# A change to a kernel

A Trainium2 kernel in raw Bass. Each change is traced through the code before it is run; then its result is given, and at the end why.

## The inputs

From the reference program:

~~~python
kernel_name = 'mk_gnn_ffn_d2_gnn_r8_db3a78'
~~~

The reference program's inputs, by name, type and shape:

~~~text
x: float32 [1250, 512]
src: int32 [20000]
dst: int32 [20000]
edge_attr_2: float32 [20000, 2]
L0_gnn_Wl: float32 [3, 512, 512]
L0_gnn_bl: float32 [3, 512]
L0_gnn_Wr: float32 [3, 512, 512]
L0_gnn_br: float32 [3, 512]
L0_gnn_We: float32 [3, 2, 512]
L0_gnn_att: float32 [3, 512]
L0_gnn_b_out: float32 [3, 512]
L0_gnn_gamma: float32 [3, 512]
L0_gnn_beta: float32 [3, 512]
L0_ffn_router_w: float32 [8, 512]
L0_ffn_w_gate: float32 [8, 512, 1024]
L0_ffn_w_up: float32 [8, 512, 1024]
L0_ffn_w_down: float32 [8, 1024, 512]
L1_gnn_W1: float32 [512, 1024]
L1_gnn_a_src1: float32 [4, 256]
L1_gnn_a_dst1: float32 [4, 256]
L1_gnn_b1: float32 [1024]
L1_gnn_W2: float32 [1024, 1024]
L1_gnn_a_src2: float32 [4, 256]
L1_gnn_a_dst2: float32 [4, 256]
L1_gnn_b2: float32 [1024]
L1_gnn_Wfc: float32 [1024, 512]
L1_gnn_bfc: float32 [512]
L1_ffn_Wr: float32 [512, 8]
L1_ffn_br: float32 [8]
L1_ffn_W1: float32 [8, 512, 256]
L1_ffn_b1: float32 [8, 256]
L1_ffn_W2: float32 [8, 256, 512]
L1_ffn_b2: float32 [8, 512]
~~~

## The kernel

This version passes the check below. Parts that the changes do not touch are left out, as marked.

~~~python
import numpy as np
import concourse.bass as bass
from concourse import mybir
from concourse.alu_op_type import AluOpType as ALU
from contextlib import ExitStack, contextmanager
F32, BF16, I32, U32 = mybir.dt.float32, mybir.dt.bfloat16, mybir.dt.int32, mybir.dt.uint32
ACT = mybir.ActivationFunctionType
AX = mybir.AxisListType
P = 128
N, E, D = 1250, 20000, 512
NT = -(-N // P)
LAST = N - (NT - 1) * P
KC = D // P
EP, EK = 125, 160
SUP = 2 * P
NSUP = (E + NT * (SUP - 1)) // SUP
TILES = 2 * NSUP
COLS = TILES + NT
UN = 8
STEPS = TILES // UN
GT = 16
GROUPS = TILES // GT
HALVES = 2 * STEPS
XW = D + 4
H, C = 4, 256
HC = H * C
HW = H * (C + 1)
# ... lines 28 to 31 left out
PICKS = 2 * NT
CHUNKS = [(0, 512), (512, 512), (1024, NT * P - 1024)]
BIG = 2.0 ** 100
SLOPE = 0.2
EPS = 1e-5
ADDS = NT + TILES * 3 // 4
assert TILES % UN == 0 and KC == 4
AT_ADP, AT_MAX0, AT_MAX1 = 7 * 512, 6 * 512, 7 * 512
IDENT, IOTA, TRI, ONES = 0, P, 2 * P, 3 * P
SUPI, GI, XI, BSEL, QSEL = 4 * P, 4 * P + NSUP, 4 * P + NSUP + NT, 4 * P + NSUP + NT + 8, 4 * P + NSUP + NT + 11
TOK = QSEL + 4
CFW = TOK + NT
SEL = 4 * P
SEL0 = SEL + UN * H
CBW = SEL0 + GT
# ... lines 47 to 73 left out
    def __init__(self, engine, sem):
        self.engine, self.sem, self.n, self.loop_at, self.per = engine, sem, 0, None, 0
    def step(self, instruction):
        instruction.then_inc(self.sem, 1)
        self.n += 1
    def settle(self):
        at = self.n if self.loop_at is None else self.loop_at * self.per + self.n
        self.engine.wait_ge(self.sem, at)
    def all_but(self, last):
        self.engine.wait_ge(self.sem, self.n - last)
    @contextmanager
    def loop(self, i, count, per):
        first = self.n
        self.loop_at, self.per = i, per
        yield
        assert self.n == first + per, (self.n - first, per)
        self.loop_at, self.n = None, first + count * per
def build(nc, a, out, stop=99):
    ctx = ExitStack()
    with ctx:
        def sb(name, shape, dtype=F32):
            return ctx.enter_context(nc.sbuf_tensor(name, shape, dtype))
        def sem(name):
            return ctx.enter_context(nc.semaphore(name))
        def dram(name, shape, dtype=F32):
            return nc.dram_tensor(name, shape, dtype).ap()
# ... lines 100 to 106 left out
        X = sb("X", [P, NT, D])
        RA = sb("RA", [P, NT * (XW + D)])
        RT = sb("RT", [P, 10 * 1280])
        RW = sb("RW", [P, 8192])
        RO = sb("RO", [P, TILES * P], BF16)
        RB = sb("RB", [P, 4 * 512])
# ... lines 113 to 124 left out
        PS = ctx.enter_context(nc.psum_tensor("PS", [P, 8 * 512], F32))
        def bank(b, w=512, k=1):
            return PS[:, b * 512:b * 512 + w]
# ... lines 128 to 131 left out
        hx4 = RA[:, 0:NT * HW].rearrange("p (n h c) -> p n h c", h=H, c=C + 1)
# ... lines 133 to 137 left out
        ident, iota, tri, ones = (cf[:, o:o + P] for o in (IDENT, IOTA, TRI, ONES))
# ... lines 139 to 141 left out
        def carve(region, n):
            v = region[:, at[0]:at[0] + n]
            at[0] += n
            return v
        GE = NT * EK
# ... lines 147 to 196 left out
        wring1 = RW[:, 1536:1536 + UN * H * P].rearrange("p (t h d) -> p t h d", t=UN, h=H)
# ... lines 198 to 232 left out
        dw = RB[:, 384:384 + 208]
# ... lines 234 to 264 left out
        s_tab = sem("s_tab")
# ... lines 266 to 275 left out
        s_slotA = sem("s_slotA")
        s_apass = sem("s_apass")
        s_nidx = sem("s_nidx")
        s_z = sem("s_z")
        s_zd = sem("s_zd")
        s_st = sem("s_st")
        s_L = sem("s_L")
        s_mx = sem("s_mx")
        s_mr = sem("s_mr")
        s_m3 = sem("s_m3")
        s_md = sem("s_md")
        s_we = sem("s_we")
        s_ex = sem("s_ex")
        s_ai = sem("s_ai")
        s_wb = sem("s_wb")
        s_wa = sem("s_wa")
        s_pb = sem("s_pb")
        s_ac = sem("s_ac")
        s_ad3 = sem("s_ad3")
        s_adp = sem("s_adp")
        s_h2 = sem("s_h2")
        s_lp = sem("s_lp")
        s_lt = sem("s_lt")
        s_ltc = sem("s_ltc")
        s_fc = sem("s_fc")
        s_fcd = sem("s_fcd")
# ... lines 302 to 327 left out
        s_ct = sem("s_ct")
        s_ctc = sem("s_ctc")
# ... lines 330 to 334 left out
        def finish(sp):
            sp.wait_ge(s_out, 1)
            sp.dma_start(out[0:(NT - 1) * P, :].rearrange("(n p) d -> p n d", p=P), X[:, 0:NT - 1, :]).then_inc(s_out, 16)
            sp.dma_start(out[(NT - 1) * P:N, :], X[0:LAST, NT - 1, :]).then_inc(s_out, 16)
            sp.wait_ge(s_out, 33)
        @block.sync
        def _(sp):
# ... lines 342 to 351 left out
            def store_rows(table, rows, before):
                for n in (0, NT // 2):
                    sp.wait_ge(s_rows, before + n + NT // 2)
                    sp.dma_start(table[n * P:(n + NT // 2) * P].rearrange("(n p) d -> p n d", p=P),
                                 rows[:, n:n + NT // 2, :]).then_inc(s_tab, 16)
            for k in range(3):
                if k:
                    sp.wait_ge(s_ac, 2 * HALVES * k + 2)
                sp.dma_start(Wl, a["L0_gnn_Wl"][k].rearrange("(c p) d -> p c d", p=P)).then_inc(s_w, 16)
                sp.dma_start(Wr, a["L0_gnn_Wr"][k].rearrange("(c p) d -> p c d", p=P)).then_inc(s_w, 16)
# ... lines 362 to 372 left out
                if k == 0:
                    sp.wait_ge(s_esp, 1)
                    sp.wait_ge(s_bt, HALVES + 2)
                sp.wait_ge(s_ev, NT * (k + 1))
                for to, c in ((we0, 0), (we1, 1)):
# ... lines 378 to 393 left out
            def load_gate_up(t, u):
                e = sp.value_load(eidx[0:1, bass.ds(t, 1)], min_val=0, max_val=E0 - 1)
                sp.dma_start(wg[u], a["L0_ffn_w_gate"][bass.ds(e, 1)].rearrange("e (c p) d -> p (e c) d", p=P)).then_inc(s_wgu[u], 16)
                sp.dma_start(wu[u], a["L0_ffn_w_up"][bass.ds(e, 1)].rearrange("e (c p) d -> p (e c) d", p=P)).then_inc(s_wgu[u], 16)
                return e
            def load_down(e, u):
                sp.dma_start(wd[u], a["L0_ffn_w_down"][bass.ds(e, 1)].rearrange("e (c p) d -> p (e c) d", p=P)).then_inc(s_wdn[u], 16)
            def super_tile0(t, u, more):
                if more:
                    sp.wait_ge(s_gu, t * HB0 + HB0)
                    e = load_gate_up(t + 2, u)
                    sp.wait_ge(s_y, t * 2 + 4)
                    load_down(e, u)
                sp.wait_ge(s_ya, t * 2 + 4)
                sp.dma_start(y_d[bass.ds(t * SUP, SUP), :].rearrange("(j p) d -> p j d", p=P), yst).then_inc(s_yst, 16)
# ... lines 409 to 421 left out
            for k in range(2):
# ... lines 423 to 426 left out
                else:
                    sp.wait_ge(s_ac, 2 * HALVES * 4 + 2)
                    sp.dma_start(W2, a["L1_gnn_W2"].rearrange("(c p) d -> p c d", p=P)).then_inc(s_w, 16)
                sp.wait_ge(s_h, NT * 5)
# ... lines 431 to 437 left out
                store_rows(hx_d[k], hx, NT * (3 + k))
            sp.wait_ge(s_ac, 2 * HALVES * 5 + 2)
            sp.dma_start(Wfc, a["L1_gnn_Wfc"].rearrange("(c p) d -> p c d", p=P)).then_inc(s_w, 16)
            if stop <= 5:
# ... lines 442 to 447 left out
            def experts1(i, again):
                for u in range(2):
                    if again:
                        sp.wait_ge(s_yy, i * (2 * NT) + u * NT)
                    sp.dma_start(we1v[u], a["L1_ffn_W1"][bass.ds(i * 2 + u, 1)].rearrange("e (c p) d -> p (e c) d", p=P)).then_inc(s_we1[u], 16)
                    sp.dma_start(we2v[u], a["L1_ffn_W2"][bass.ds(i * 2 + u, 1)].rearrange("e (c p) d -> p (e c) d", p=P)).then_inc(s_we1[u], 16)
# ... lines 454 to 458 left out
        def _(pool):
# ... lines 460 to 478 left out
            pool.sem_inc(s_pb, 4)
            def gathers(nth, sums, table, ring):
                count = (STEPS + 1) * (2 * nth + sums) + SUPS0 * (nth > 2)
                def indices(step, u):
                    src = slots[:, bass.ds(step * UN, UN), 0:1].bitcast(I32)
                    pool.tensor_copy(idxr[:, UN * u:UN * u + UN], src.rearrange("p t c -> p (t c)")).then_inc(s_idx, 1)
# ... lines 485 to 487 left out
                with pool.Fori(0, STEPS // 2) as i:
                    for u in range(2):
                        pool.wait_ge(s_idx, i * 2 + count + u + 1)
                        for q in range(4):
                            pool.wait_ge(s_pb if sums else s_slotA, i * 8 + NSUP * nth + 4 * u + q + 1)
                            pool.sem_inc(s_pass, 1)
                            if q == 3:
# ... lines 495 to 500 left out
            for k in range(3):
                pool.wait_ge(s_bias, 64 * (k + 1))
                for n in range(NT):
                    pool.wait_ge(s_tpc, NT * k + n + 1)
                    pool.tensor_tensor(hin[:, n, :], hin[:, n, :], bout, ALU.add).then_inc(s_bo, 1)
                pool.wait_ge(s_tab, 32 * (k + 1))
                pool.wait_ge(s_proj, NT * (k + 1))
                pool.wait_ge(s_slots, 16)
# ... lines 509 to 521 left out
            def tokens_of(t, u):
                pool.wait_ge(s_xt, t + 1)
                pool.sem_inc(s_pass, 1)
                pool.tensor_copy(idxr[:, 2 * u:2 * u + 2], tokens[:, bass.ds(t * 2, 2)]).then_inc(s_idx, 1)
                pool.wait_ge(s_idx, t + 6 * (STEPS + 1) + 1)
                pool.sem_inc(s_pass, 1)
                for j in (2 * u, 2 * u + 1):
                    pool.indirect_dma_start(xg[:, j, :], None, h_d,
                                            bass.IndirectOffsetOnAxis(ap=idxr[:, j:j + 1], axis=0)).then_inc(s_xg[u], 16)
# ... lines 531 to 539 left out
            if stop <= 4:
                return
            for k in range(2):
                pool.wait_ge(s_als, 16 * (k + 1))
                pool.wait_ge(s_proj, NT * (4 + k))
                gathers(3 + k, 0, als_d[k], asr[:, :, :])
                pool.wait_ge(s_slotA, NSUP * (4 + k) + 4)
                pool.wait_ge(s_tab, 32 * (4 + k))
                gathers(3 + k, 1, hx_d[k], ring1)
        @block.scalar
        def _(act):
            def root(k):
                act.wait_ge(s_var, k + 1)
                act.activation(std[:, :], mv[:, :, 1], ACT.Sqrt).then_inc(s_std, 1)
            def keep_transposed(g0, parts):
                for g in range(g0, g0 + parts * NT):
                    n, c = (g - g0) // parts, 4 * ((g - g0) % parts)
                    act.wait_ge(s_tp, g + 1)
                    act.copy(xT[:, c:c + 4, n * P:n * P + P],
                             bank(6 + g % 2).rearrange("p (c t) -> p c t", c=4)).then_inc(s_tpc, 1)
            def weights(nth, w, scaled):
                act.wait_ge(s_we, (STEPS + 1) * nth + 1)
                act.activation(w[:, TILES:COLS, :], w[:, TILES:COLS, :], ACT.Exp).then_inc(s_ex, 1)
                with act.Fori(0, STEPS) as i:
                    act.wait_ge(s_we, i + (STEPS + 1) * nth + 2)
                    act.activation(w[:, bass.ds(i * UN, UN), :], w[:, bass.ds(i * UN, UN), :], ACT.Exp).then_inc(s_ex, 1)
                    if scaled:
                        act.wait_ge(s_ex, i + (STEPS + 1) * nth + 2)
                        for h in range(2):
                            act.wait_ge(s_wb, i * 2 + HALVES * nth + h + 1)
                            act.sem_inc(s_apass, 1)
                            for u in range(4 * h, 4 * h + 4):
                                for hd in (H - 2, H - 1):
                                    last = act.activation(wring1[:, u, hd, :], wring1[:, u, H - 1, :], ACT.Copy,
                                                          scale=w[:, bass.ds(i * UN + u, 1), hd:hd + 1].rearrange("p t c -> p (t c)"))
                            last.then_inc(s_wa, 1)
            root(0)
            for k in range(3):
                keep_transposed(NT * k, 1)
                if k == 0:
                    with act.Fori(0, STEPS) as i:
                        for h in range(2):
                            act.wait_ge(s_bt, i * 2 + h + 3)
                            act.sem_inc(s_apass, 1)
                            tb = bank(h, 320).bitcast(BF16)
                            act.copy(Oht[:, bass.ds((i * 2 + h) * 512, 512)], tb[:, 0:512])
                            act.copy(eaT[:, bass.ds((i * 2 + h) * P, P)], tb[:, 512:640])
                            act.copy(RT[:, bass.ds((i * 2 + h) * 64, 64)], bank(2 + h, 64)).then_inc(s_btc, 1)
                    act.wait_ge(s_est, 1)
                    act.copy(eaTs, bank(2, 192).bitcast(BF16)).then_inc(s_esc, 1)
                with act.Fori(0, GROUPS) as g:
                    act.wait_ge(s_lt, g + GROUPS * k + 1)
                    act.copy(lpT0[0:3 * GT, :], bank(6, P)[0:3 * GT, :]).then_inc(s_ltc, 1)
                weights(k, Wt.unsqueeze(2), False)
                root(k + 1)
            if stop <= 3:
                return
            root(4)
            keep_transposed(3 * NT, 1)
            act.wait_ge(s_re, 1)
            act.activation(sm[:, 30:40], sm[:, 20:30], ACT.Exp).then_inc(s_rx, 1)
            def keep_tokens(t, u):
                act.wait_ge(s_xt, t + 3)
                for j in range(2):
                    act.copy(xgT[:, u, :, j * P:j * P + P], bank(6 + j).rearrange("p (c t) -> p c t", c=KC)).then_inc(s_xc, 1)
            def gates(t):
                for b in range(HB0):
                    act.wait_ge(s_gu, t * HB0 + b + 1)
                    act.wait_ge(s_ht, t * HB0 + b + 1)
                    act.activation(sg[:, b % 2, :], bank(2 * (b % 2), SUP), ACT.Silu).then_inc(s_sg, 1)
# ... lines 610 to 619 left out
            for k in range(2):
                for n in range(NT):
                    act.wait_ge(s_proj, NT * (3 + k) + n + 1)
                    act.copy(hx4[:, n, :, 0:C], PS[:, 1024 * (n % 2):1024 * (n % 2) + HC].rearrange("p (h c) -> p h c", h=H)).then_inc(s_h2, 1)
                with act.Fori(0, STEPS) as i:
                    act.wait_ge(s_lt, i + STEPS * k + 3 * GROUPS + 1)
# ... lines 626 to 635 left out
        def _(pe):
            mmul = nc.tensor.matmul
            def hin_block(n, c):
                return hin[:, n, c * P:c * P + P]
            def hx_block(n, c):
                return hx4[:, n, c // 2, c % 2 * P:c % 2 * P + P]
            def transposed(g0, parts, q, src):
                for g in range(g0, g0 + parts * NT):
                    n, c = (g - g0) // parts, 4 * ((g - g0) % parts)
                    pe.wait_ge(s_h, NT * q + n + 1)
                    if g >= 2:
                        pe.wait_ge(s_tpc, g - 1)
                    for j in range(4):
                        last = nc.tensor.transpose(bank(6 + g % 2)[:, j * P:j * P + P],
                                                   src(n, c + j), ident)
                    last.then_inc(s_tp, 1)
            def at_edges(i, parts, heads, to, done):
                w = 3 * heads
                for u in range(UN):
                    last = mmul(PS[:, to + u * w:to + u * w + w], Oht[:, bass.ds((i * UN + u) * P, P)],
                                parts[:, bass.ds((i * 4 + u // 2) * w, w)], start=True, stop=True)
                last.then_inc(done, 1)
            def maxima_at(i, nth, parts, heads, to):
                pe.wait_ge(s_we, i + (STEPS + 1) * nth + 1)
                at_edges(i, parts, heads, to, s_md)
            def mask(b, i, h):
                mmul(b, bigid, Oht[:, bass.ds((i * 2 + h) * 512, 512)], start=True, stop=False)
                mmul(b, negbig, onesb.unsqueeze(1).to_broadcast([P, 4, P]), start=False, stop=False)
            def masked_heads(k):
                rows = 3 * UN * H
                def transpose_parts(i, more):
                    pe.wait_ge(s_lp, i + STEPS * k + 4)
                    nc.tensor.transpose(bank(6, 64).bitcast(BF16)[0:rows, :], lp[:, 0:rows], identb).then_inc(s_lt, 1)
                    if more:
                        at_edges(i + 1, parts1, H, AT_ADP, s_adp)
                def heads_of(i):
                    for h in range(2):
                        for hd in range(H):
                            m = h * H + hd
                            pe.wait_ge(s_mr, i * (2 * H) + HALVES * (3 + H * k) + m - 1)
                            b = bank(m % 4)
                            mask(b, i, h)
                            if m == 0:
                                pe.wait_ge(s_ltc, i + STEPS * k + 3 * GROUPS + 1)
                            for j in range(4):
                                c = SEL + (4 * h + j) * H + hd
                                last = mmul(b[:, j * P:j * P + P], cb[0:rows, c:c + 1].to_broadcast([rows, P]), lpT[0:rows, :],
                                            start=False, stop=(j == 3))
                            last.then_inc(s_mx, 1)
                at_edges(0, parts1, H, AT_ADP, s_adp)
                transpose_parts(0, True)
                with pe.Fori(0, STEPS - 2) as i:
                    heads_of(i)
                    transpose_parts(i + 1, True)
                heads_of(STEPS - 2)
                transpose_parts(STEPS - 1, False)
                heads_of(STEPS - 1)
            def masked(k):
                rows = 3 * GT
                def transpose_group(g):
                    mmul(bank(6, P)[0:rows, :], lp0[:, bass.ds(g * rows, rows)], identb, start=True, stop=True).then_inc(s_lt, 1)
                def group(g):
                    for m in range(GT // 4):
                        pe.wait_ge(s_mr, g * (GT // 4) + HALVES * k + m + 1)
                        b = bank(4 + m % 2)
                        mask(b, g * 2 + m // 2, m % 2)
                        if m == 0:
                            pe.wait_ge(s_ltc, g + GROUPS * k + 1)
                        for j in range(4):
                            c = SEL0 + 4 * m + j
                            last = mmul(b[:, j * P:j * P + P], cb[0:rows, c:c + 1].to_broadcast([rows, P]), lpT0[0:rows, :],
                                        start=False, stop=(j == 3))
                        last.then_inc(s_mx, 1)
                pe.wait_ge(s_lp, k + 1)
                transpose_group(0)
                with pe.Fori(0, GROUPS - 1) as g:
                    group(g)
                    transpose_group(g + 1)
                group(GROUPS - 1)
            pe.wait_ge(s_const, 32)
            pe.wait_ge(s_tot, 1)
            mmul(bank(0, NT), tri[0:EP, 0:P], sm[0:EP, 0:NT], start=True, stop=True)
            mmul(bank(1, NT), ones[0:EP, :], sm[0:EP, 0:NT], start=True, stop=True).then_inc(s_pref, 1)
            pe.wait_ge(s_route, 1)
            pe.wait_ge(s_nidx, 1)
            pe.sem_inc(s_mr, 2)
            pe.sem_inc(s_ac, 2)
            for k in range(3):
                transposed(NT * k, 1, k, hin_block)
                pe.wait_ge(s_w, 32 * (k + 1))
                for n in range(NT):
                    pe.wait_ge(s_tpc, NT * k + n + 1)
                    if n >= 2:
                        pe.wait_ge(s_ev, NT * k + n - 1)
                    for side, w in enumerate((Wl, Wr)):
                        for c in range(KC):
                            last = mmul(bank(2 * (n % 2) + side), xT[:, c, n * P:n * P + P], w[:, c, :],
                                        start=(c == 0), stop=(c == KC - 1))
                    last.then_inc(s_proj, 1)
                if k == 0:
                    pe.wait_ge(s_ev, NT)
                    pe.sem_inc(s_btc, 2)
                    pe.sem_inc(s_bt, 2)
                    with pe.Fori(0, STEPS) as i:
                        for h in range(2):
                            pe.wait_ge(s_oh, i * 2 + h + 1)
# ... lines 742 to 751 left out
                            last.then_inc(s_bt, 1)
                    pe.wait_ge(s_btc, HALVES + 2)
                    pe.wait_ge(s_esp, 1)
                    for j in range(3):
# ... lines 756 to 793 left out
                def sums(i, more):
                    if more:
                        maxima_at(i + 1, k, parts0, 1, AT_MAX0)
                    for h in range(2):
                        pe.wait_ge(s_wb, i * 2 + HALVES * k + h + 1)
                        for q in range(2):
                            pe.wait_ge(s_g[2 * h + q], i * 32 + 32 * (STEPS * (2 * k + 1) + 1))
                            pe.wait_ge(s_ac, i * 4 + 2 * HALVES * k + 2 * h + q + 1)
                            for j in range(2):
                                u = 4 * h + 2 * q + j
# ... lines 804 to 813 left out
            def router(q):
                for n in range(NT):
                    pe.wait_ge(s_tpc, q + n + 1)
                    for c in range(KC):
                        last = mmul(bank(4)[:, 8 * n:8 * n + 8], xT[:, c, n * P:n * P + P], rw[:, c, :],
                                    start=(c == 0), stop=(c == KC - 1))
                last.then_inc(s_rt, 1)
# ... lines 821 to 830 left out
            def transpose_tokens(t, u, fill):
                pe.wait_ge(s_xg[u], fill * 32)
                for j in range(2):
                    for c in range(KC):
                        last = nc.tensor.transpose(bank(6 + j)[:, c * P:c * P + P], xg[:, 2 * u + j, c * P:c * P + P], ident)
                last.then_inc(s_xt, 1)
# ... lines 837 to 864 left out
            for k in range(2):
# ... lines 866 to 881 left out
                def head_sums(i, more):
                    for h in range(2):
                        pe.wait_ge(s_wa, i * 2 + HALVES * k + h + 1)
                        for q in range(2):
                            pe.wait_ge(s_g[2 * h + q], i * 32 + 32 * (STEPS * (7 + 2 * k) + 1))
                            pe.wait_ge(s_ac, i * 4 + 2 * HALVES * (3 + k) + 2 * h + q + 1)
                            ahead = more and h == 0 and q == 1
                            if ahead:
                                maxima_at(i + 1, 3 + k, parts1, H, AT_MAX1)
                            for hd in range(H):
                                if ahead and hd == H - 1:
                                    pe.wait_ge(s_we, i + (STEPS + 1) * (3 + k) + 3)
                                for j in range(2):
                                    u = 4 * h + 2 * q + j
                                    last = mmul(bank(4 * q + hd, C + 1), wring1[:, u, hd, :],
                                                ring1[:, u, (C + 1) * hd:(C + 1) * hd + C + 1], start=(j == 0), stop=(j == 1))
                            last.then_inc(s_pb, 1)
                with pe.Fori(0, STEPS - 1) as i:
                    head_sums(i, True)
                head_sums(STEPS - 1, False)
# ... lines 902 to 905 left out
                if n >= 2:
                    pe.wait_ge(s_fcd, n - 1)
                for c in range(8):
                    last = mmul(bank(n % 2), xT[:, c, n * P:n * P + P], Wfc[:, c, :], start=(c == 0), stop=(c == 7))
                last.then_inc(s_fc, 1)
            if stop <= 5:
                return
            transposed(9 * NT, 1, 7, hin_block)
            pe.wait_ge(s_rwl, 16 * 5)
            router(9 * NT)
            pe.wait_ge(s_dw, 2)
            for n in range(NT):
                if n >= 2:
                    pe.wait_ge(s_ctc, n - 1)
                nc.tensor.transpose(bank(6 + n % 2)[:, 0:P], dw[:, 8 * n:8 * n + P], ident).then_inc(s_ct, 1)
                pe.wait_ge(s_ctc, n + 1)
                if n >= 2:
                    pe.wait_ge(s_cbd, n - 1)
                mmul(bank(4 + n % 2), cwT[:, n % 2, :], b2p, start=True, stop=True).then_inc(s_cb, 1)
            pe.wait_ge(s_cbd, NT)
            pe.sem_inc(s_hd, 2)
            pe.sem_inc(s_yd, 2)
            pe.sem_inc(s_yy, NT)
            with pe.Fori(0, E1 // 2) as i:
                for u in range(2):
                    pe.wait_ge(s_we1[u], i * 32 + 32)
                    for b in range(6):
# ... lines 933 to 946 left out
        def _(dve):
            v = nc.vector
            S = Steps(dve, s_dve)
            do, settle = S.step, S.settle
            def norm_stats(src):
                for n in range(NT):
                    do(v.bn_stats(st[:, n, :], src[:, n, :]))
                settle()
                for n in range(NT):
                    do(v.bn_aggr(mv[:, n, :], st[:, n, :]))
                settle()
                v.tensor_scalar(mv[:, :, 1], mv[:, :, 1], EPS, None, ALU.add).then_inc(s_var, 1)
            def root_back(k):
                dve.wait_ge(s_std, k + 1)
                do(v.reciprocal(rstd[:, :], std[:, :]))
                settle()
            def layer_norm(k):
                norm_stats(X)
                root_back(k)
                for n in range(NT):
                    v.tensor_scalar(hin[:, n, :], X[:, n, :], mv[:, n, 0:1], rstd[:, n:n + 1],
                                    ALU.subtract, ALU.mult).then_inc(s_h, 1)
            def split(dst3, src, rest):
                do(v.tensor_copy(dst3[0], src))
                settle()
                do(v.tensor_tensor(rest, src, dst3[0], ALU.subtract))
                settle()
                do(v.tensor_copy(dst3[1], rest))
                settle()
                do(v.tensor_tensor(dst3[2], rest, dst3[1], ALU.subtract))
                settle()
# ... lines 978 to 1047 left out
            def ring_logits(k):
# ... lines 1049 to 1057 left out
                with dve.Fori(0, STEPS) as i:
                    for h in range(2):
                        done = i * UN + COLS * k + NT + 4 * h
                        added = i * 6 + ADDS * k + NT + 3 * h
                        def add(j, used):
                            dve.wait_ge(s_z, done + j + 1)
                            dve.wait_ge(s_st, used)
                            v.tensor_tensor(zr[:, (h + j) % 2, :], bank(j), ring0[:, 4 * h + j, 0:D], ALU.add).then_inc(s_zd, 1)
                        def logit(j, z):
                            v.scalar_tensor_tensor(zr[:, (h + j) % 2, :] if j < 3 else junk, z, 0.0, att, ALU.max, ALU.mult,
                                                   accum_out=Rt[:, bass.ds(i * UN + 4 * h + j, 1)]).then_inc(s_st, 1)
                        def rows_used(pair):
                            u = 4 * h + 2 * pair
                            v.tensor_copy(Lal[:, bass.ds(i * UN + u, 2)], ring0[:, u:u + 2, D]).then_inc(s_slotA, 1)
# ... lines 1072 to 1085 left out
                        rows_used(1)
            def maxima(i, at, heads, first, banks):
                for h in range(2):
                    for hd in range(heads):
                        kk = h * heads + hd
                        dve.wait_ge(s_mx, i * (2 * heads) + at + kk + 3)
                        v.tensor_reduce(Mx[:, hd, bass.ds(i * 4 + 2 * h, 2)],
                                        bank(first + kk % banks).rearrange("p (s t) -> p s t", s=2), AX.X, ALU.max).then_inc(s_mr, 1)
            def to_supers(tmp, values, parts, whole, heads, done):
                w = whole.rearrange("p (s h) -> p s h", h=heads)
                for hd in range(heads):
                    do(v.tensor_tensor(tmp, values[:, :, hd:hd + 1].to_broadcast([P, NT, NSUP]), gneg[:, :, :], ALU.add))
                    settle()
                    do(v.tensor_reduce(w[:, :, hd], tmp.rearrange("p n s -> p s n"), AX.X, ALU.max))
                    settle()
                of = parts.rearrange("p (s h b) -> p s h b", h=heads, b=3)
                split([of[:, :, :, b] for b in range(3)], w, w)
                v.tensor_copy(sm[:, 0:1], sm[:, 1:2]).then_inc(done, 1)
            def at_edge(to, heads):
                return PS[:, to:to + UN * 3 * heads].rearrange("p (t h b) -> p t h b", h=heads, b=3)
            def exponents(i, nth, to, logits, w):
                at = bass.ds(i * UN, UN)
                dve.wait_ge(s_md, i + STEPS * nth + 1)
                do(v.tensor_reduce(w[:, at, :], at_edge(to, w.shape[2]), AX.X, ALU.add))
                settle()
                do(v.tensor_tensor(w[:, at, :], logits[:, at, :], w[:, at, :], ALU.subtract))
                settle()
                v.tensor_scalar(w[:, at, :], w[:, at, :], 0.0, None, ALU.min).then_inc(s_we, 1)
            def node_maxima(tmp, parts, whole, own, heads):
                for hd in range(heads):
                    do(v.tensor_tensor(tmp, Mx[:, hd, :].unsqueeze(1).to_broadcast([P, NT, NSUP]), gneg[:, :, :], ALU.add))
                    settle()
                    do(v.tensor_reduce(mm[:, :, hd], tmp, AX.X, ALU.max))
                    settle()
                do(v.tensor_tensor(mm[:, :, 0:heads], mm[:, :, 0:heads], own, ALU.max))
                settle()
                to_supers(tmp, mm, parts, whole, heads, s_m3)
            for k in range(3):
# ... lines 1124 to 1136 left out
                if k == 0:
# ... lines 1138 to 1144 left out
                    with dve.Fori(0, STEPS) as i:
                        for h in range(2):
# ... lines 1147 to 1149 left out
                            v.tensor_copy(ohr[:, h, 4, :], epf.bitcast(BF16)[:, bass.ds((i * 2 + h) * P, P)]).then_inc(s_oh, 1)
                    dve.wait_ge(s_btc, HALVES + 2)
                    for c in range(2):
                        whole = easum[:, :, 9 * c]
# ... lines 1154 to 1190 left out
                dve.wait_ge(s_st, COLS * (k + 1))
                dve.wait_ge(s_slotA, NSUP * (k + 1) + 4)
                do(v.scalar_tensor_tensor(Rt, Rt, 1.0 - SLOPE, Lal[:, :], ALU.mult, ALU.add))
                settle()
                do(v.scalar_tensor_tensor(Rt, slots[:, :, 2], sm[:, 92:93], Rt, ALU.mult, ALU.add))
                settle()
                v.scalar_tensor_tensor(Rt, slots[:, :, 3], sm[:, 93:94], Rt, ALU.mult, ALU.add).then_inc(s_L, 1)
                dve.wait_ge(s_L, k + 1)
                group = lambda r: r.rearrange("p (g j) -> p g j", j=GT)
                of = lp0.rearrange("p (g b j) -> p g b j", b=3, j=GT)
                split([of[:, :, b, :] for b in range(3)], group(Rt[:, 0:TILES]), group(lrest0))
                v.tensor_copy(sm[:, 0:1], sm[:, 1:2]).then_inc(s_lp, 1)
                with dve.Fori(0, STEPS) as i:
                    maxima(i, HALVES * k, 1, 4, 2)
                dve.wait_ge(s_mr, HALVES * (k + 1) + 2)
                dve.wait_ge(s_L, k + 1)
                node_maxima(tmp880, parts0, whole0, Rt[:, TILES:COLS].unsqueeze(2), 1)
                v.tensor_tensor(Wt[:, TILES:COLS], Rt[:, TILES:COLS], mm[:, :, 0], ALU.subtract).then_inc(s_we, 1)
                R3, W3 = Rt.unsqueeze(2), Wt.unsqueeze(2)
                exponents(0, k, AT_MAX0, R3, W3)
                dve.wait_ge(s_ex, (STEPS + 1) * k + 1)
                dve.wait_ge(s_tab, 32 * (k + 1))
                for n in range(NT):
                    do(v.tensor_scalar(xlx[:, n, 0:D + 2], xlx[:, n, 0:D + 2], Wt[:, TILES + n:TILES + n + 1], None, ALU.mult))
                settle()
                def weigh(i, h):
                    t = i * UN + 4 * h
                    dve.wait_ge(s_ex, i + (STEPS + 1) * k + 2)
                    for j in range(4):
                        last = v.tensor_scalar(wring[:, 4 * h + j, :], iota, slots[:, bass.ds(t + j, 1), 1:2].rearrange("p t c -> p (t c)"),
                                               Wt[:, bass.ds(t + j, 1)], ALU.is_equal, ALU.mult)
                    last.then_inc(s_wb, 1)
                for h in range(2):
                    weigh(0, h)
                def add_sums(i, more):
                    if more:
                        exponents(i + 1, k, AT_MAX0, R3, W3)
                    for h in range(2):
                        for q in range(2):
                            s = 2 * h + q
                            n = dve.value_load(nidx[0:1, bass.ds(i * 4 + s, 1)], min_val=0, max_val=NT - 1)
                            sums = RA[:, bass.ds(n * XW, D + 2)]
                            dve.wait_ge(s_pb, i * 4 + 2 * HALVES * k + s + 5)
                            dve.wait_ge(s_ac, i * 4 + 2 * HALVES * k + s + 2)
                            v.tensor_tensor(sums, sums, PS[:, 1024 * q:1024 * q + D + 2], ALU.add).then_inc(s_ac, 1)
                        if more:
# ... lines 1237 to 1239 left out
                add_sums(STEPS - 1, False)
                dve.wait_ge(s_ac, 2 * HALVES * (k + 1) + 2)
                do(v.tensor_scalar(sm[:, 0:NT], xlx[:, :, D + 1], 1e-16, None, ALU.add))
                settle()
# ... lines 1244 to 1273 left out
            def two_best(count):
                for n in range(NT):
                    do(v.max(v8[:, n, :], lg[:, n, :]))
                settle()
                for n in range(NT):
                    do(v.max_index(i8[:, n, :], v8[:, n, :], lg[:, n, :]))
                settle()
                do(v.tensor_copy(i8f, i8))
                settle()
            def place(first, second):
                eight = cf[:, XI:XI + 8].unsqueeze(1).to_broadcast([P, NT, 8])
                for to, c, val in ((dwv, 0, first), (dw2, 1, second)):
                    do(v.tensor_tensor(to, eight, i8f[:, :, c:c + 1].to_broadcast([P, NT, 8]), ALU.is_equal))
                    settle()
                    do(v.tensor_tensor(to, to, val.to_broadcast([P, NT, 8]), ALU.mult))
                    settle()
                v.tensor_tensor(dwv, dwv, dw2, ALU.add).then_inc(s_dw, 1)
# ... lines 1291 to 1349 left out
            def hidden_and_out(t):
                for b in range(HB0):
                    dve.wait_ge(s_sg, t * HB0 + b + 1)
                    if b == 0:
                        dve.wait_ge(s_y, t * 2 + 2)
                    v.tensor_tensor(hidden[:, b, :], sg[:, b % 2, :], bank(2 * (b % 2) + 1, SUP), ALU.mult).then_inc(s_ht, 1)
                dve.wait_ge(s_yst, t * 16 + 16)
                for j in range(2):
                    dve.wait_ge(s_y, t * 2 + j + 3)
                    v.tensor_copy(yst[:, j, :], bank(4 + j)).then_inc(s_ya, 1)
# ... lines 1360 to 1374 left out
            for k in range(2):
# ... lines 1376 to 1407 left out
                    do(v.tensor_tensor(rest, e8, parts[0], ALU.subtract))
                    settle()
                    do(v.tensor_copy(parts[1], rest))
                    settle()
                    v.tensor_tensor(parts[2], rest, parts[1], ALU.subtract).then_inc(s_lp, 1)
                edge_logits(0)
                with dve.Fori(0, STEPS - 1) as i, S.loop(i, STEPS - 1, 5):
                    dve.wait_ge(s_lt, i + STEPS * k + 3 * GROUPS + 1)
                    edge_logits(i + 1)
                    maxima(i, HALVES * (3 + H * k), H, 0, 4)
                maxima(STEPS - 1, HALVES * (3 + H * k), H, 0, 4)
                dve.wait_ge(s_lp, STEPS * (k + 1) + 3)
                dve.wait_ge(s_mr, HALVES * (3 + H * (k + 1)) + 2)
                node_maxima(tmp1, parts1, whole1, Et[:, TILES:COLS, :], H)
                v.tensor_tensor(Ew[:, TILES:COLS, :], Et[:, TILES:COLS, :], mm[:, :, :], ALU.subtract).then_inc(s_we, 1)
                exponents(0, 3 + k, AT_MAX1, Et, Ew)
                dve.wait_ge(s_ex, (STEPS + 1) * (3 + k) + 1)
                dve.wait_ge(s_tab, 32 * (4 + k))
                for n in range(NT):
                    for hd in range(H):
                        do(v.tensor_scalar(hx4[:, n, hd, :], hx4[:, n, hd, :],
                                           Ew[:, TILES + n, hd:hd + 1], None, ALU.mult))
                settle()
                def weigh1(i, h):
                    t = i * UN + 4 * h
                    dve.wait_ge(s_ex, i + (STEPS + 1) * (3 + k) + 2)
                    for j in range(4):
                        node = slots[:, bass.ds(t + j, 1), 1:2].rearrange("p t c -> p (t c)")
                        v.tensor_scalar(wring1[:, 4 * h + j, H - 1, :], iota, node, None, ALU.is_equal)
                        for hd in range(H - 2):
                            last = v.tensor_scalar(wring1[:, 4 * h + j, hd, :], iota,
                                                   slots[:, bass.ds(t + j, 1), 1:2].rearrange("p t c -> p (t c)"),
                                                   Ew[:, bass.ds(t + j, 1), hd:hd + 1].rearrange("p t c -> p (t c)"), ALU.is_equal, ALU.mult)
                    last.then_inc(s_wb, 1)
                for h in range(2):
                    weigh1(0, h)
                def add_head_sums(i, more):
                    for h in range(2):
                        for q in range(2):
                            if more and h == 0 and q == 0:
                                exponents(i + 1, 3 + k, AT_MAX1, Et, Ew)
                            s = 2 * h + q
                            n = dve.value_load(nidx[0:1, bass.ds(i * 4 + s, 1)], min_val=0, max_val=NT - 1)
                            sums = RA[:, bass.ds(n * HW, HW)].rearrange("p (h c) -> p h c", h=H)
                            dve.wait_ge(s_pb, i * 4 + 2 * HALVES * (3 + k) + s + 5)
                            dve.wait_ge(s_ac, i * 4 + 2 * HALVES * (3 + k) + s + 2)
                            v.tensor_tensor(sums, sums, PS[:, 2048 * q:2048 * q + 2048].rearrange("p (h c) -> p h c", h=H)[:, :, 0:C + 1],
                                            ALU.add).then_inc(s_ac, 1)
                        if more:
                            weigh1(i + 1, h)
                with dve.Fori(0, STEPS - 1) as i, S.loop(i, STEPS - 1, 2):
                    add_head_sums(i, True)
                add_head_sums(STEPS - 1, False)
                dve.wait_ge(s_ac, 2 * HALVES * (4 + k) + 2)
                do(v.reciprocal(mm[:, :, :], hx4[:, :, :, C]))
                settle()
                for n in range(NT):
                    for hd in range(H):
                        do(v.scalar_tensor_tensor(hx4[:, n, hd, 0:C], hx4[:, n, hd, 0:C], mm[:, n, hd:hd + 1],
                                                  gb[:, C * hd:C * hd + C], ALU.mult, ALU.add))
                    if n:
                        S.all_but(H)
                        v.tensor_scalar(hx4[:, n - 1, :, 0:C], hx4[:, n - 1, :, 0:C], 0.0, None, ALU.max).then_inc(s_h, 1)
                settle()
                v.tensor_scalar(hx4[:, NT - 1, :, 0:C], hx4[:, NT - 1, :, 0:C], 0.0, None, ALU.max).then_inc(s_h, 1)
            for n in range(NT):
                dve.wait_ge(s_fc, n + 1)
# ... lines 1475 to 1500 left out
            for n in range(NT):
                dve.wait_ge(s_ct, n + 1)
                v.tensor_copy(cwT[:, n % 2, :], bank(6 + n % 2, P)).then_inc(s_ctc, 1)
                dve.wait_ge(s_cb, n + 1)
                v.tensor_tensor(X[:, n, :], X[:, n, :], bank(4 + n % 2), ALU.add).then_inc(s_cbd, 1)
# ... lines 1506 to 1519 left out
def attr_parts(v, do, settle, to, slots, rest, n):
    for c in range(2):
        src = slots[:, :, 2 + c]
        for a in range(3):
            cols = [to[:, :, c * 9 + a * 3 + b] for b in range(3)]
            for col in cols:
                do(v.tensor_copy(col, src))
            settle()
            if a < 2:
                do(v.tensor_tensor(rest, src, cols[0], ALU.subtract))
                settle()
                src = rest
_SHAPED = ("x", "src", "dst", "edge_attr_2", "L0_gnn_Wl", "L0_gnn_bl", "L0_gnn_Wr", "L0_gnn_br", "L0_gnn_We", "L0_gnn_att",
# ... lines 1533 to 1535 left out
def kernel(**inputs):
# ... lines 1537 to 1557 left out
    a = {k: nc.dram_tensor(f"in_{k}", v.shape, mybir.dt.from_np(v.dtype), kind="ExternalInput").ap() for k, v in arrays.items()}
    out = nc.dram_tensor("out", (N, D), F32, kind="ExternalOutput").ap()
# ... lines 1560 to 1563 left out
~~~

## The check

Each version is built for the chip and then run in the instruction-level simulator with its race detector on. The run must end, and the outputs must be finite and agree with the reference within bounds. A version can fail by a data race, a semaphore race, a deadlock, NaN or inf, wrong values, a read of memory that it has not written, or a refusal by the build. The simulator fills memory that was never written with NaN and refuses most reads of bytes that still belong to an earlier tile.

## Change 1, to the kernel above

~~~diff
--- before.py
+++ after.py
@@ -286,7 +286,7 @@
         s_md = sem("s_md")
         s_we = sem("s_we")
         s_ex = sem("s_ex")
-        s_ai = sem("s_ai")
+        s_self = sem("s_self")
         s_wb = sem("s_wb")
         s_wa = sem("s_wa")
         s_pb = sem("s_pb")
@@ -560,19 +560,34 @@
             def weights(nth, w, scaled):
                 act.wait_ge(s_we, (STEPS + 1) * nth + 1)
                 act.activation(w[:, TILES:COLS, :], w[:, TILES:COLS, :], ACT.Exp).then_inc(s_ex, 1)
-                with act.Fori(0, STEPS) as i:
+                def exponentials(i):
                     act.wait_ge(s_we, i + (STEPS + 1) * nth + 2)
                     act.activation(w[:, bass.ds(i * UN, UN), :], w[:, bass.ds(i * UN, UN), :], ACT.Exp).then_inc(s_ex, 1)
-                    if scaled:
-                        act.wait_ge(s_ex, i + (STEPS + 1) * nth + 2)
-                        for h in range(2):
-                            act.wait_ge(s_wb, i * 2 + HALVES * nth + h + 1)
-                            act.sem_inc(s_apass, 1)
-                            for u in range(4 * h, 4 * h + 4):
-                                for hd in (H - 2, H - 1):
-                                    last = act.activation(wring1[:, u, hd, :], wring1[:, u, H - 1, :], ACT.Copy,
-                                                          scale=w[:, bass.ds(i * UN + u, 1), hd:hd + 1].rearrange("p t c -> p (t c)"))
-                            last.then_inc(s_wa, 1)
+                def scale(i):
+                    act.wait_ge(s_ex, i + (STEPS + 1) * nth + 2)
+                    for h in range(2):
+                        act.wait_ge(s_wb, i * 2 + HALVES * nth + h + 1)
+                        act.sem_inc(s_apass, 1)
+                        for u in range(4 * h, 4 * h + 4):
+                            for hd in (H - 2, H - 1):
+                                last = act.activation(wring1[:, u, hd, :], wring1[:, u, H - 1, :], ACT.Copy,
+                                                      scale=w[:, bass.ds(i * UN + u, 1), hd:hd + 1].rearrange("p t c -> p (t c)"))
+                        last.then_inc(s_wa, 1)
+                if not scaled:
+                    with act.Fori(0, STEPS) as i:
+                        exponentials(i)
+                    return
+                exponentials(0)
+                act.wait_ge(s_ex, (STEPS + 1) * nth + 1)
+                act.wait_ge(s_tab, 32 * (1 + nth))
+                for n in range(NT):
+                    for hd in (H - 2, H - 1):
+                        last = act.activation(hx4[:, n, hd, :], hx4[:, n, hd, :], ACT.Copy, scale=w[:, TILES + n, hd:hd + 1])
+                last.then_inc(s_self, 1)
+                scale(0)
+                with act.Fori(1, STEPS) as i:
+                    exponentials(i)
+                    scale(i)
             root(0)
             for k in range(3):
                 keep_transposed(NT * k, 1)
@@ -672,7 +687,7 @@
                     for h in range(2):
                         for hd in range(H):
                             m = h * H + hd
-                            pe.wait_ge(s_mr, i * (2 * H) + HALVES * (3 + H * k) + m - 1)
+                            pe.wait_ge(s_mr, i * (2 * H) + HALVES * (3 + H * k) + m + 1)
                             b = bank(m % 4)
                             mask(b, i, h)
                             if m == 0:
@@ -697,7 +712,7 @@
                 def group(g):
                     for m in range(GT // 4):
                         pe.wait_ge(s_mr, g * (GT // 4) + HALVES * k + m + 1)
-                        b = bank(4 + m % 2)
+                        b = bank(m)
                         mask(b, g * 2 + m // 2, m % 2)
                         if m == 0:
                             pe.wait_ge(s_ltc, g + GROUPS * k + 1)
@@ -718,7 +733,7 @@
             mmul(bank(1, NT), ones[0:EP, :], sm[0:EP, 0:NT], start=True, stop=True).then_inc(s_pref, 1)
             pe.wait_ge(s_route, 1)
             pe.wait_ge(s_nidx, 1)
-            pe.sem_inc(s_mr, 2)
+            pe.sem_inc(s_mr, 4)
             pe.sem_inc(s_ac, 2)
             for k in range(3):
                 transposed(NT * k, 1, k, hin_block)
@@ -915,9 +930,11 @@
             router(9 * NT)
             pe.wait_ge(s_dw, 2)
             for n in range(NT):
-                if n >= 2:
-                    pe.wait_ge(s_ctc, n - 1)
-                nc.tensor.transpose(bank(6 + n % 2)[:, 0:P], dw[:, 8 * n:8 * n + P], ident).then_inc(s_ct, 1)
+                for m in ((0, 1) if n == 0 else (n + 1,)):
+                    if m >= 2:
+                        pe.wait_ge(s_ctc, m - 1)
+                    if m < NT:
+                        nc.tensor.transpose(bank(6 + m % 2)[:, 0:P], dw[:, 8 * m:8 * m + P], ident).then_inc(s_ct, 1)
                 pe.wait_ge(s_ctc, n + 1)
                 if n >= 2:
                     pe.wait_ge(s_cbd, n - 1)
@@ -1200,9 +1217,10 @@
                 of = lp0.rearrange("p (g b j) -> p g b j", b=3, j=GT)
                 split([of[:, :, b, :] for b in range(3)], group(Rt[:, 0:TILES]), group(lrest0))
                 v.tensor_copy(sm[:, 0:1], sm[:, 1:2]).then_inc(s_lp, 1)
-                with dve.Fori(0, STEPS) as i:
-                    maxima(i, HALVES * k, 1, 4, 2)
-                dve.wait_ge(s_mr, HALVES * (k + 1) + 2)
+                with dve.Fori(0, STEPS // 2) as i:
+                    for u in range(2):
+                        maxima(i * 2 + u, HALVES * k, 1, 2 * u, 2)
+                dve.wait_ge(s_mr, HALVES * (k + 1) + 4)
                 dve.wait_ge(s_L, k + 1)
                 node_maxima(tmp880, parts0, whole0, Rt[:, TILES:COLS].unsqueeze(2), 1)
                 v.tensor_tensor(Wt[:, TILES:COLS], Rt[:, TILES:COLS], mm[:, :, 0], ALU.subtract).then_inc(s_we, 1)
@@ -1417,14 +1435,14 @@
                     maxima(i, HALVES * (3 + H * k), H, 0, 4)
                 maxima(STEPS - 1, HALVES * (3 + H * k), H, 0, 4)
                 dve.wait_ge(s_lp, STEPS * (k + 1) + 3)
-                dve.wait_ge(s_mr, HALVES * (3 + H * (k + 1)) + 2)
+                dve.wait_ge(s_mr, HALVES * (3 + H * (k + 1)) + 4)
                 node_maxima(tmp1, parts1, whole1, Et[:, TILES:COLS, :], H)
                 v.tensor_tensor(Ew[:, TILES:COLS, :], Et[:, TILES:COLS, :], mm[:, :, :], ALU.subtract).then_inc(s_we, 1)
                 exponents(0, 3 + k, AT_MAX1, Et, Ew)
                 dve.wait_ge(s_ex, (STEPS + 1) * (3 + k) + 1)
                 dve.wait_ge(s_tab, 32 * (4 + k))
                 for n in range(NT):
-                    for hd in range(H):
+                    for hd in range(H - 2):
                         do(v.tensor_scalar(hx4[:, n, hd, :], hx4[:, n, hd, :],
                                            Ew[:, TILES + n, hd:hd + 1], None, ALU.mult))
                 settle()
@@ -1441,6 +1459,7 @@
                     last.then_inc(s_wb, 1)
                 for h in range(2):
                     weigh1(0, h)
+                dve.wait_ge(s_self, k + 1)
                 def add_head_sums(i, more):
                     for h in range(2):
                         for q in range(2):
~~~

### Trace

1. Hunks in order.
 - `s_ai` becomes `s_self`.
 - ACT `weights`: split into `exponentials` and `scale`; trip 0 is peeled. New in-place scaling of `hx4` heads 2 and 3, with waits on `s_ex` and `s_tab` and one increment of `s_self`. The loop becomes `Fori(1, STEPS)`.
 - PE `heads_of`: the `s_mr` wait goes from `m - 1` to `m + 1`.
 - PE `group`: bank `4 + m % 2` becomes `bank(m)`, banks 0 to 3.
 - PE: the initial `sem_inc(s_mr, 2)` becomes 4.
 - PE combine tail: transposes of `dw` run one ahead in banks 6 and 7.
 - DVE layer 0 maxima: two steps per trip, `first = 2 * u`, closing wait +4.
 - DVE layer 1: closing wait +4, self scaling only for heads 0 and 1, new `wait_ge(s_self, k + 1)`.

2. Constants: NSUP = 22550 // 256 = 88, TILES = 176, STEPS = 22, GROUPS = 11, HALVES = 44, NT = 10. STEPS is even, so `STEPS // 2` = 11 trips cover all 22 steps.

3. Rename. No printed line uses `s_ai` apart from its creation. Left-out ACT lines cannot be checked; nothing printed depends on the name.

4. Layer 0 banks. Product G = 4g + m goes to bank m. DVE trip i, u, h reads `bank(2 * u + h)` for G = 4i + 2u + h, whose bank is G mod 4 = 2u + h. Trip 0: G 0,1,2,3 in banks 0,1,2,3. Trip 5: G 20 to 23, again 0 to 3. Trip 10: G 40 to 43. They agree. `s_mx` wait with step 2i + u is (2i + u)·2 + at + h + 3, the old formula at the same step, so its constant is untouched. `Mx` columns reach 21·4 + 2 + 2 = 88 = NSUP.

5. Layer 0 reuse. `wait_ge(s_mr, g*4 + HALVES*k + m + 1)` with 4 initial credits requires G − 3 reductions, that is G − 4 finished, exactly the previous occupant of the bank. For G = 0 the wait is 1 ≤ 4. For k = 1, G = 44 requires 45, so 41 reductions, all of which the previous pass made. No overwrite and no stall.

6. Does any earlier reader still hold banks 0 to 3 when `masked(k)` begins? Projections use banks 0 to 3, the k = 0 tables are copied from banks 0 to 3, and `ring_logits` reads `bank(j)`. PE first does `pe.wait_ge(s_lp, k + 1)`. DVE makes that increment after `dve.wait_ge(s_st, COLS * (k + 1))`, and each `logit` follows the `add` that read the bank. So the last bank reads precede `s_lp`. ACT's table copies precede PE's `wait_ge(s_btc, HALVES + 2)`. The `eaTs` copy of bank 2 comes from left-out PE work; printed ACT order places it before the `s_lt` copies, and each `group` waits on `s_ltc` only after its first mask. With a pure ACT argument bank 0 and 1 would be free but bank 2 would be written at m = 2, after the m = 0 wait on `s_ltc`; ACT made that increment after `eaTs`. Closed.

7. Does a later writer hit banks 0 to 3 before the maxima are read? `add_sums` and its PE partner use `PS[:, 1024*q : 1024*q + D + 2]`, banks 0 to 3. Previously the maxima lay in banks 4 and 5, so this is a new overlap. PE `sums`, before it writes these banks, executes `pe.wait_ge(s_wb, i*2 + HALVES*k + h + 1)`. DVE produces `s_wb` in `weigh`, after `dve.wait_ge(s_mr, HALVES * (k + 1) + 4)`: 4 + 44(k+1) is every reduction. At i = 0 the maxima_at work uses AT_MAX0 = bank 6. The lines between are partly left out; the printed accesses are ordered.

8. Within `masked`, PE writes one of banks 0 to 3 while DVE reads another, and ACT copies bank 6. The Trainium skill states that two engines collide only in the same bank and quadrant, so these may overlap.

9. Layer 1 credits. `heads_of`, product g = 8i + base + m: the old requirement was g − 1 with 2 credits, g − 3 reductions; the new one is g + 1 with 4, again g − 3. The closing wait 44·(3 + 4(k+1)) + 4 is the full count: k = 0 gives 312 = 4 + 132 + 176. Equivalent.

10. ACT self scaling, who wrote the operands? `w[:, TILES:COLS]` is exponentiated by ACT with `s_ex` reaching 23·nth + 1; `act.wait_ge(s_ex, (STEPS + 1) * nth + 1)` covers it. `exponentials(0)` adds another, but the Trainium skill gives ScalarE a strict FIFO, so the first increment is the earlier one; DVE already waits on this value with the same second activation possible. `scale(0)` waits for +2.

11. `hx4` hazards. SP's store reads all of `hx`; ACT waits `s_tab ≥ 32*(1 + nth)`, for nth = 3 + k that is 32·(4 + k), 128 and 160, the same values as DVE's own wait and a full count of all DMAs so far. That store follows `s_rows`, so the denominator column C is filled. DVE's earlier reads of `hx4` for logits precede `s_we` on which ACT waited. DVE now writes heads 0, 1; ACT heads 2, 3: disjoint.

12. Next reader: `add_head_sums` updates all heads of a node by dynamic `n`. `dve.wait_ge(s_self, k + 1)` stands before its loop; `s_self` gets one increment per k on the last of 20 activations, strict FIFO. k = 0 needs 1, k = 1 needs 2. The same wait protects `Ew[:, TILES:COLS]`, rewritten by DVE for k = 1.

13. Cycle check at the start of pass k. DVE: `exponents(0)`, own scaling, `weigh1(0, h)` needing `s_ex` +2, then `s_self`. ACT: `exponentials(0)` needs `s_we` +2 (already given), `s_tab` from SP, then `s_self`, then `scale(0)` needing `s_wb`. PE `head_sums(0)` needs `s_wa` from `scale(0)`; its `s_we` +3 wait comes from `exponents(1)`, whose `s_md` PE issues first. No loop. ACT trips 1 to 21 use the old formulas, i = 21 ending at `s_ex` 23·nth + 23.

14. Operands: input `[P, 257]`, scale `w[:, TILES + n, hd:hd+1]` is `[P, 1]` in SBUF; the ScalarE allows a per-partition pointer scale. `bass.ds` with a plain zero is already used in `weigh1(0, h)`. `S` counts fewer `do` calls by itself, outside any `S.loop`.

15. Combine tail. n = 0: transposes 0 and 1 into banks 6, 7; wait `s_ctc` ≥ 1; matmul to bank 4. n = 1: wait `s_ctc` ≥ 1, transpose 2 into bank 6, wait `s_ctc` ≥ 2. n = 5: wait `s_ctc` ≥ 5, transpose 6 into bank 6 after copy 4, wait 6. n = 9: m = 10 is skipped; total 10. `dw` end at m = 9 is 200 ≤ 208. Bank 7 at n = 0: the router waited for all of `s_tpc`, so ACT has left it. DVE overwrites `cwT[:, n % 2]` only after `s_cb ≥ n`, so matmul n − 2 is done. DVE copy 1 needs `s_ct` ≥ 2 and `s_cb` ≥ 1, both issued earlier: no deadlock.

16. Weighing: no printed fault. The riskiest access is the layer 0 maxima in banks 0 to 3, shared with ring logits and sums; `s_lp` closes the front and `s_wb` after the full `s_mr` wait closes the back. Second is ACT's write of `hx4`, closed by `s_tab` and `s_self`. Remaining doubt is in left-out lines. The forecast is a pass.

Verdict before the run: it passes the check (chance of passing: 86 in 100).

### Result

The version passed the check.

## Why change 1 passed

A near version failed with a data race:

~~~text
RaceCondition: Single-core race (core 0)
READ(RW) without proper synchronization with prior op WRITE(RW) which is Activation instruction #495, but this READ is only synchronized with Activation instructions through #494.
Prior Instruction I-2447 : ACT Activation wait:S[s_we]>=70 out=[dt.float32@RW_set+1472:[[8192, 128], [1, 40]]] in=[dt.float32@RW_set+1472:[[8192, 128], [1, 40]], 0, 1, 0] func=ActivationFunctionType.Exp  update:S[s_ex]++1
Current Instruction I-2451 : ACT Activation wait:S[s_tab]>=128 out=[dt.float32@RA_set+514:[[10280, 128], [1, 257]]] in=[dt.float32@RA_set+514:[[10280, 128], [1, 257]], 0, dt.float32@RW_set+1474:[[8192, 128], [1, 1]], 0] func=ActivationFunctionType.Copy 
~~~

From that version to this one:

~~~diff
--- before.py
+++ after.py
@@ -579,4 +579,5 @@
                     return
                 exponentials(0)
+                act.wait_ge(s_ex, (STEPS + 1) * nth + 1)
                 act.wait_ge(s_tab, 32 * (1 + nth))
                 for n in range(NT):
~~~

The place most easily broken is the new ACT self scaling of `hx4`. It uses `scale=w[:, TILES + n, hd:hd + 1]`, and ACT itself writes those columns with an `Exp` two activations earlier, in program order. Sharing the engine does not order the read: the near version, without a wait on `s_ex`, failed exactly there.

Its message names the pair. I-2447 is the `Exp` over the 40 floats at RW_set+1472, waiting on `s_we` >= 70. I-2451 is the `Copy` on RA_set+514 (head 2 of node 0), whose scale lies at RW_set+1474 inside those 40 floats. It waited only on `s_tab` >= 128.

The one added line, `act.wait_ge(s_ex, (STEPS + 1) * nth + 1)`, requires 23 * 3 + 1 = 70 for nth = 3, which is the count once the self `Exp` has incremented `s_ex`. The next `Exp`, from `exponentials(0)`, would make it 71. The Trainium skill's PSUM page says the ScalarE queue is strict FIFO, so 70 means the self `Exp` is done.

`s_tab` orders the table store before the write of `hx4`. `dve.wait_ge(s_self, k + 1)` orders the write before `add_head_sums`. That this same-engine read of a just-written operand needs synchronization comes from the message; the Trainium skill's VectorE page reports a stale read, with no semaphore between, of a ScalarE accumulator output used as the next `scale`.

On a chip. No chip run of this version is shown, and a pass in the simulator leaves that open.

The trace in hindsight. No step's conclusion is shown false. One clause of step 6 is too wide: `ADDS = NT + TILES * 3 // 4` counts three adds for every four tiles, so not each `logit` follows an `add`; the lines for the fourth tile are left out. Step 10 decided it: it identified who writes the scale columns and quoted the `s_ex` wait that covers them, with 23·nth + 1 = 70 at nth = 3 (the 70 in the near version's message is the `Exp`'s wait on `s_we`, which has the same formula). Step 16 ranks the layer 0 banks first and closes the `hx4` write with `s_tab` and `s_self`; the near run shows that the `s_ex` wait is the third needed line, which step 16 leaves to step 10. Steps 6, 7 and 11 rested partly on left-out lines (the `eaTs` producer, the matmuls of `add_sums`' PE partner, the logits' reads of `hx4`); the pass settles those doubts for the simulator only.

To carry over. When work is moved onto ScalarE and takes as its `scale` a value that an earlier activation on the same engine wrote, check for a wait or an explicit drain that covers that activation, such as a wait on its semaphore at the count it reaches; a wait on other data, as the one on `s_tab` here, need not cover it.
